# A change to a kernel

A Trainium2 kernel in Tile for eight cores. Each change is traced through the code before it is run; then its result is given, and at the end why.

## The inputs

From the reference program:

~~~python
kernel_name = 'mk_adaln_d1_jaxref_r4_8f7cc7'
_drawn_inputs = setup_float32
def setup_float32(seed: int=0):
    np.random.seed(seed)
    _w = jnp.asarray
    def _L0_attn_setup():
        import jax, jax.numpy as jnp
        import numpy as np
        import math
        DIM = 256
        H = 16
        DK = DIM // H
        SEG = 128
        NN = 2
        DIL = 4
        B, L = (2, 2048)
        def _attn(q, k, v):
            scores = jnp.einsum('bshqd,bshkd->bshqk', q, k) / math.sqrt(q.shape[-1])
            a = jax.nn.softmax(scores, axis=-1)
            return jnp.einsum('bshqk,bshkd->bshqd', a, v)
        key = jax.random.key(0)
        ks = jax.random.split(key, 9)
        scale = 1.0 / math.sqrt(DIM)
        def lin(k):
            return jax.random.normal(k, (DIM, DIM), jnp.float32) * scale
        return {'x': jax.random.normal(ks[0], (B, L, DIM), jnp.float32), 'Wq': lin(ks[1]), 'bq': jnp.zeros((DIM,), jnp.float32), 'Wk': lin(ks[2]), 'bk': jnp.zeros((DIM,), jnp.float32), 'Wv': lin(ks[3]), 'bv': jnp.zeros((DIM,), jnp.float32), 'Wo': lin(ks[4]), 'bo': jnp.zeros((DIM,), jnp.float32)}
    _L0_attn_in = _L0_attn_setup()
    def _L0_ffn_setup():
        import jax, jax.numpy as jnp
        import numpy as np
        B, N, D, E, R, K = (4, 512, 256, 8, 64, 2)
        key = jax.random.key(0)
        ks = jax.random.split(key, 5)
        scale = 0.02
        return {'x': jax.random.normal(ks[0], (B, N, D), dtype=jnp.float32), 'gate_w': jax.random.normal(ks[1], (D, E), dtype=jnp.float32) * scale, 'Wu': jax.random.normal(ks[2], (E, D, R), dtype=jnp.float32) * scale, 'Wv': jax.random.normal(ks[3], (E, D, R), dtype=jnp.float32) * scale, 'Wo': jax.random.normal(ks[4], (E, R, D), dtype=jnp.float32) * scale}
    _L0_ffn_in = _L0_ffn_setup()
    _L0_c = _w((lambda *s: np.random.randn(*s).astype(np.float32) * 0.05)(8, 256))
    _L0_wmod = _w((lambda *s: np.random.randn(*s).astype(np.float32) * 0.05)(256, 6 * 256) * 256 ** (-0.5))
    _d = {'L0_attn_x': _L0_attn_in['x'], 'L0_attn_Wq': _L0_attn_in['Wq'], 'L0_attn_bq': _L0_attn_in['bq'], 'L0_attn_Wk': _L0_attn_in['Wk'], 'L0_attn_bk': _L0_attn_in['bk'], 'L0_attn_Wv': _L0_attn_in['Wv'], 'L0_attn_bv': _L0_attn_in['bv'], 'L0_attn_Wo': _L0_attn_in['Wo'], 'L0_attn_bo': _L0_attn_in['bo'], 'L0_ffn_gate_w': _L0_ffn_in['gate_w'], 'L0_ffn_Wu': _L0_ffn_in['Wu'], 'L0_ffn_Wv': _L0_ffn_in['Wv'], 'L0_ffn_Wo': _L0_ffn_in['Wo'], 'L0_c': _L0_c, 'L0_wmod': _L0_wmod}
    _x0 = _d['L0_attn_x']
    _d['L0_attn_x'] = jax.random.normal(jax.random.fold_in(jax.random.key(0), 1), (8, 2048, 256), dtype=_x0.dtype)
    del _x0
    return _d
def setup_float32(seed=0):
    import zlib
    import numpy as np
    out = dict(_drawn_inputs(seed))
    spreads = {'L0_attn_bq': (0.0, 0.8),
     'L0_attn_bk': (0.0, 0.8),
     'L0_attn_bv': (0.0, 0.1),
     'L0_attn_bo': (0.0, 0.332)}
    factors = {'L0_ffn_gate_w': 8.0, 'L0_ffn_Wu': 8.0, 'L0_ffn_Wv': 8.0, 'L0_ffn_Wo': 8.0}
    for name, (base, spread) in spreads.items():
        noise = np.random.default_rng([zlib.crc32(name.encode()), seed]).standard_normal(out[name].shape)
        drawn = base * np.exp(spread * noise) if base else spread * noise
        out[name] = jnp.asarray(drawn.astype(out[name].dtype))
    for name, factor in factors.items():
        out[name] = (out[name] * factor).astype(out[name].dtype)
    return out
def setup_inputs():
    return {k: jnp.asarray(v).astype(jnp.bfloat16) for k, v in setup_float32(0).items()}
~~~

## The kernel

This version passes the check below. Parts that the changes do not touch are left out, as marked.

~~~python
import ml_dtypes
import numpy as np
import concourse.bass as bass
from concourse import mybir
from concourse.libnrt import (
    PhysicalAddress,
    get_dma_mask_from_physical,
    logical_to_physical_core_id,
)
BF = mybir.dt.bfloat16
F32 = mybir.dt.float32
U32, I32 = mybir.dt.uint32, mybir.dt.int32
ACT = mybir.ActivationFunctionType
ALU = mybir.AluOpType
AX = mybir.AxisListType
ENG = mybir.EngineType
ALL = ("core_a", "core_b", "hbm")
NSEG, NH, DK = 16, 16, 16
OFFS = (-2, 1, -1, 2)
EPS = 1e-5
CHUNKS = ((0, 4), (4, 4), (8, 4), (12, 2), (14, 1), (15, 1))
X2B = 3
EXP_NS = 478
RZ_MIN, RZ_MAX = 2.0 ** -57, 2.0 ** 57
PE_RATE = 1.95
def input_shard_spec():
    return {
        "L0_attn_x": (ALL, None, None),
        "L0_c": (ALL, None),
    }
def kernel(tc, ins, outs):
# ... lines 32 to 34 left out
    V, S, G, T = nc.vector, nc.scalar, nc.gpsimd, nc.tensor
# ... lines 36 to 54 left out
    cst_d = nc.inline_tensor(cst_np, "cst")
    import contextlib
    with contextlib.ExitStack() as ex:
        cp = ex.enter_context(tc.sbuf_pool(name="const", bufs=1))
        wk = ex.enter_context(tc.sbuf_pool(name="work", bufs=2))
        psS = ex.enter_context(tc.psum_pool(name="psS", bufs=4))
        psO = ex.enter_context(tc.psum_pool(name="psO", bufs=2))
        psM = ex.enter_context(tc.psum_pool(name="psM", bufs=2))
        rp = ex.enter_context(tc.tile_pool(name="rp", bufs=1, space=bass.MemoryType.DRAM))
        dr = ex.enter_context(tc.tile_pool(name="dr", bufs=2, space=bass.MemoryType.DRAM))
        def const(shape, dt, name):
            return cp.tile(shape, dt, name=name)
# ... lines 67 to 78 left out
        wof = const([128, 4, 256], BF, "wof")
        cst = const([128, 12], F32, "cst")
        idt = const([128, 2, 128], BF, "idt")
        sel = const([8, 4, 128], BF, "sel")
        gmask = const([24, 3, 8], F32, "gmask")
        ident, ident4 = idt[:, 0], idt[:, 1]
        mE, mO, epsc = cst[:, 0:1], cst[:, 1:2], cst[:, 2:3]
        iota8 = cst[:, 4:12]
        bq, bk, bv, bo_c = (bcols[:, i] for i in range(4))
        wz = const([128, 256], BF, "wz")
        G.memset(wz[:], 0.0)
        pwz = psO.tile([128, 512], F32, name="pwz", tag="O")
        def warm(n, dst=None):
            d = pwz[:, 0:256] if dst is None else dst
            for _ in range(n):
                T.matmul(d, wz[:, 0:128], wz[:, 0:d.shape[-1]], start=True, stop=True)
        warm(16)
        D = nc.sync.dma_start
        wmod_d = ins["L0_wmod"].rearrange("(k p) n -> p k n", p=128)
        def load_x(g):
            D(x_sb[:, g * 4:(g + 1) * 4, :],
              x_d[0, g * 512:(g + 1) * 512, :].rearrange("(t p) c -> p t c", p=128))
        def load_w(t, n):
            D(t[:], ins["L0_attn_" + n].rearrange("(k p) n -> p k n", p=128))
        S.dma_start(c_col[:], ins["L0_c"][0, :].rearrange("(k p) -> p k", p=128))
        S.dma_start(cst[:], cst_d[:])
        load_x(0)
        S.dma_start(wmod[:, :, 0:512], wmod_d[:, :, 0:512])
# ... lines 107 to 128 left out
        D(gmask[:], gm_d[:])
        kT = const([128, 2, 2048], BF, "kT")
        kd = const([128, 2, 19, 2, 32], BF, "kd")
        qEO = const([128, 2, NSEG, 2, 128], BF, "qEO")
        v_sb = const([128, NSEG, NH, 17], BF, "v_sb")
        VD = const([128, NSEG, 4, NH * 17], BF, "VD")
# ... lines 135 to 138 left out
        V.memset(v_sb[:, :, :, 16:17], 1.0)
        def zero_vd(eng, segs):
            for s in segs:
                eng.memset(VD[:, s], 0.0)
                for s_, g in ((0, 0), (0, 2), (1, 0), (14, 3), (15, 1), (15, 3)):
                    if s_ == s:
                        eng.memset(VDh[32 * g:32 * g + 32, s, g, :, 16:17], 1.0)
        zero_vd(G, range(6))
        ec = const([128, 2], F32, "ec")
        rc = const([128, 2], F32, "rc")
        scf = const([128, 2], F32, "scf")
        schl = const([128, 2, 2], BF, "schl")
        schf = const([128, 2, 2], F32, "schf")
        mod = const([128, 12], F32, "mod")
        ca = const([128, 2], F32, "ca")
        cb = const([128, 2], F32, "cb")
        bqkf = const([128, 2, 2], F32, "bqkf")
        bqf, bkf = bqkf[:, 0], bqkf[:, 1]
        S.activation(ec[:], c_col[:], ACT.Exp, scale=-1.0)
        V.tensor_scalar(ec[:], ec[:], 1.0, None, ALU.add)
        V.reciprocal(rc[:], ec[:])
        V.tensor_tensor(scf[:], c_col[:], rc[:], ALU.mult)
        V.tensor_copy(schl[:, :, 0], scf[:])
        V.tensor_tensor(schl[:, :, 1], scf[:], schl[:, :, 0], ALU.subtract)
        def mod_cols(j0, j1):
            pm = psM.tile([128, 512], F32, name="pm", tag="m")
            for j in range(j0, j1):
                for k in range(2):
                    T.matmul(pm[:, 2 * (j - j0):2 * (j - j0) + 2], wmod[:, k, j * 128:(j + 1) * 128], schl[:, k],
                             start=k == 0, stop=k == 1)
            V.tensor_reduce(mod[:, j0:j1], pm[:, 0:2 * (j1 - j0)].rearrange("p (j i) -> p j i", i=2), AX.X, ALU.add)
        mod_cols(0, 4)
        warm(18)
        sa, sb = mod[:, 0:2], mod[:, 6:8]
        V.tensor_scalar(ca[:], mod[:, 2:4], 1.0, None, ALU.add)
        def ln_scale(mv, n, name):
            va = wk.tile([128, n], F32, name=name + "_va")
            rs = wk.tile([128, n], F32, name=name + "_rs")
            nm = wk.tile([128, n], F32, name=name + "_nm")
            V.tensor_scalar(va[:], mv[:, :, 1], EPS, None, ALU.add)
            V.tensor_scalar(rs.bitcast(I32), va.bitcast(I32), -0.5, float(0x5F3759DF), ALU.mult, ALU.add)
            for _ in range(2):
                V.tensor_tensor(nm[:], rs[:], rs[:], ALU.mult)
                V.scalar_tensor_tensor(nm[:], nm[:], -0.5, va[:], ALU.mult, ALU.mult)
                V.scalar_tensor_tensor(rs[:], nm[:], 1.5, rs[:], ALU.add, ALU.mult)
            V.scalar_tensor_tensor(nm[:], mv[:, :, 0], -1.0, rs[:], ALU.mult, ALU.mult)
            return rs, nm
        def ln_apply(eng, src_of, n, mv, name):
            rs, nm = ln_scale(mv, n, name)
            xh = wk.tile([128, n, 256], BF, name=name + "_xh")
            for t in range(n):
                eng.tensor_scalar(xh[:, t], src_of(t), rs[:, t:t + 1], nm[:, t:t + 1], ALU.mult, ALU.add)
            return xh, rs
        def transpose_mod(xh, hT, ct, n, scale, bias, on_act=False):
            pt = psM.tile([128, n * 128], BF, name="pt", tag="m")
            for t in range(n):
                T.transpose(pt[:, t * 128:(t + 1) * 128], xh[:, t, ct * 128:(ct + 1) * 128], ident)
            if on_act:
                S.activation(hT[:, ct], pt[:], ACT.Identity, bias=bias[:, ct:ct + 1], scale=scale[:, ct:ct + 1])
            else:
                V.tensor_scalar(hT[:, ct], pt[:], scale[:, ct:ct + 1], bias[:, ct:ct + 1], ALU.mult, ALU.add)
        clk = dict(pe=0.0, act=0.0, dve=0.0, cols=0)
        def pe(cols):
            clk["pe"] += cols / PE_RATE
            clk["cols"] += cols
        slots = [0.0, 0.0]
        def dve(ns, evac=True):
            clk["dve"] = max(clk["dve"], clk["pe"] + 180) + ns
            if evac:
                slots.append(clk["dve"])
            return max(0.0, clk["dve"] + 150 - clk["pe"])
        def act_evac(ns):
            clk["act"] = max(clk["act"], clk["pe"] + 180) + ns
            slots.append(clk["act"])
        def stats1(g):
            st = wk.tile([128, 4, 6], F32, name="st1")
            mv = wk.tile([128, 4, 2], F32, name="mv1")
            for t in range(4):
                V.bn_stats(st[:, t], x_sb[:, g * 4 + t])
                V.bn_aggr(mv[:, t], st[:, t])
            return mv
        def qkv(g):
            first = g == 0
            mv = stats1(g)
            if not first:
                zero_vd(G, range(4 * g + 2, min(4 * g + 6, NSEG)))
                clk["dve"] += 1640
                yield 2500
            xh, _ = ln_apply(V if first else G, lambda t: x_sb[:, g * 4 + t], 4, mv, "l1")
            yield 5000
            hT = wk.tile([128, 2, 512], BF, name="l1_hT")
            for ct in range(2):
                transpose_mod(xh, hT, ct, 4, ca, sa, on_act=first and ct == 1)
                pe(512)
                d = dve(452)
                if first:
                    warm(5 + 3 * ct)
                if ct == 1:
                    done.add(("t", g))
                yield d if ct else 0
            if first:
                V.tensor_copy(bqkf[:], bcols[:, 0:2])
            def k_part(ct):
                cs = slice(ct * 128, ct * 128 + 128)
                pk = psM.tile([128, 512], F32, name="pk", tag="m")
                for k in range(2):
                    T.matmul(pk[:], wkk[:, k, cs], hT[:, k], start=k == 0, stop=k == 1)
                pe(1024)
                dve(658)
                sl = slice(g * 512, (g + 1) * 512)
                if first:
                    S.activation(kT[:, ct, sl], pk[:], ACT.Identity, bias=bkf[:, ct:ct + 1])
                else:
                    V.tensor_scalar(kT[:, ct, sl], pk[:], bkf[:, ct:ct + 1], None, ALU.add)
                src = kT[:, ct, sl].rearrange("p (n t) -> p n t", t=128)[:, :, 0:128:4]
                eng = V if first else G
                eng.tensor_copy(kd[:, ct, g * 4:g * 4 + 4, 1], src)
                eng.tensor_copy(kd[:, ct, g * 4 + 3:g * 4 + 7, 0], src)
            def q_part(ct):
                cs = slice(ct * 128, ct * 128 + 128)
                pq = psM.tile([128, 512], F32, name="pq", tag="m")
                for k in range(2):
                    T.matmul(pq[:], wq[:, k, cs], hT[:, k], start=k == 0, stop=k == 1)
                pe(1024)
                dve(658)
                dve(526, False)
                qt = wk.tile([128, 4, 128], BF, name="qt")
                V.tensor_scalar(qt[:], pq.rearrange("p (n t) -> p n t", t=128), bqf[:, ct:ct + 1], None, ALU.add)
                eng = V
                eng.tensor_scalar(qEO[:, ct, g * 4:g * 4 + 4, 0], qt[:], mE, None, ALU.mult)
                eng.tensor_scalar(qEO[:, ct, g * 4:g * 4 + 4, 1], qt[:], mO, None, ALU.mult)
            def v_part(t2):
                pv = psM.tile([128, 2, 256], F32, name="pv", tag="m")
                for t in range(2):
                    tt = t2 * 2 + t
                    for k in range(2):
                        T.matmul(pv[:, t], hT[:, k, tt * 128:(tt + 1) * 128], wv[:, k], start=k == 0, stop=k == 1)
                pe(1024)
                s0 = g * 4 + t2 * 2
                S.activation(v_sb[:, s0:s0 + 2, :, 0:16], pv.rearrange("p t (h d) -> p t h d", d=16), ACT.Identity)
                act_evac(478)
            k_part(0)
            yield 300
            q_part(0)
            if first:
                warm(10)
            done.add(("half", g))
            yield 300
            if not first:
                k_part(1)
                yield 300
                q_part(1)
                yield 300
            for t2 in range(2):
                v_part(t2)
                if first:
                    warm(6)
                yield 300
            for gi, off in enumerate(OFFS):
                n0 = max(g * 4, off)
                n1 = min(g * 4 + 4, NSEG + off)
                (S if first and gi % 2 else nc.sync).dma_start(VD[32 * gi:32 * gi + 32, n0 - off:n1 - off, gi, :],
                                                             v_sb[0:128:4, n0:n1].rearrange("p s h d -> p s (h d)"))
            done.add(("v", g))
            if first:
                yield 0
                k_part(1)
                yield 0
                q_part(1)
                warm(8)
            done.add(g)
            yield 300
            for t2 in range(2):
                px = psM.tile([128, 2, 2, 128], BF, name="px", tag="m")
# ... lines 313 to 315 left out
                pe(512)
                s0 = g * 4 + t2 * 2
                S.activation(xT[:, s0:s0 + 2], px[:], ACT.Identity)
                act_evac(478)
                yield 0
        done = set()
        okb = const([128, NSEG, 80], BF, "okb")
        okm = const([128, 1], F32, "okm")
# ... lines 324 to 343 left out
        WG = const([128, 2, 8], F32, "WG")
        gofs = const([128, 4, 16], F32, "gofs")
        def setup():
# ... lines 347 to 350 left out
            for k in range(2):
                for i in range(2):
                    V.tensor_scalar(scb[:, k, i], ones[:], schf[:, k, i:i + 1], None, ALU.mult)
            mod_cols(4, 12)
            V.tensor_scalar(cb[:], mod[:, 8:10], 1.0, None, ALU.add)
            yield dve(700) + 200
            for i, col in enumerate((512, 1280)):
                pg = psM.tile([128, 256], F32, name="pg", tag="m")
# ... lines 359 to 362 left out
                g1 = wk.tile([128, 256], F32, name="g1", bufs=1)
                g2 = wk.tile([128, 256], F32, name="g2", bufs=1)
                g3 = wk.tile([128, 256], F32, name="g3", bufs=1)
# ... lines 366 to 383 left out
            pb = psM.tile([128, 256], F32, name="pb", tag="m")
# ... lines 385 to 392 left out
            pc = psM.tile([128, 64], F32, name="pc", tag="m")
# ... lines 394 to 401 left out
            pw2 = psM.tile([128, 2, 2, 128], BF, name="pw2", tag="m")
# ... lines 403 to 407 left out
            pwg = psM.tile([128, 2, 16], F32, name="pwg", tag="m")
# ... lines 409 to 414 left out
            gsg = wk.tile([128, 2], F32, name="gsg", bufs=1)
            gac = wk.tile([128, 2], F32, name="gac", bufs=1)
            V.tensor_scalar(gsg[:], mod[:, 4:6], 0.0, 2.0, ALU.is_ge, ALU.mult)
            V.tensor_scalar(gac[:], mod[:, 4:6], 0.25, None, ALU.max)
            V.scalar_tensor_tensor(gac[:], mod[:, 4:6], -1.0, gac[:], ALU.mult, ALU.max)
            V.scalar_tensor_tensor(gac[:], gsg[:], 1.0, gac[:], ALU.subtract, ALU.mult)
            yield dve(700) + 200
            pbc = psM.tile([128, 64], F32, name="pbc", tag="m")
# ... lines 423 to 426 left out
            bcol = wk.tile([128, 2, 3], F32, name="bcol", bufs=1)
            V.tensor_copy(bcol[:, :, 1], pbc[:, 0:2])
            V.tensor_tensor(bcol[:, :, 0], bcol[:, :, 1], bvf[:, 1], ALU.add)
            V.tensor_scalar(bcol[:, :, 1], bcol[:, :, 1], 0.25, None, ALU.mult)
            V.tensor_tensor(bcol[:, :, 0:2], bcol[:, :, 0:2], gac.unsqueeze(2).to_broadcast([128, 2, 2]), ALU.mult)
            V.tensor_copy(bcol[:, :, 2], sb)
            bhl = wk.tile([128, 2, 2, 3], BF, name="bhl", bufs=1)
# ... lines 434 to 436 left out
            pg6 = psM.tile([128, 64], F32, name="pg6", tag="m")
            for k in range(2):
                T.matmul(pg6[0:24, 0:6], Gx[:, k], bhl[:, k].rearrange("p i v -> p (i v)"), start=k == 0, stop=k == 1)
            e3 = wk.tile([24, 3], F32, name="e3", bufs=1)
            V.tensor_reduce(e3[:], pg6[0:24, 0:6].rearrange("p (i v) -> p v i", i=2), AX.X, ALU.add)
            r3 = wk.tile([24, 2, 3, 8], BF, name="r3", bufs=1)
            rf = wk.tile([24, 3, 8], F32, name="rf", bufs=1)
# ... lines 444 to 447 left out
            pgc = psM.tile([128, 64], F32, name="pgc", tag="m")
            for i in range(2):
                T.matmul(pgc[:, 0:24], ones[0:24, :], r3[:, i].rearrange("p v e -> p (v e)"), start=i == 0, stop=i == 1)
            go = wk.tile([128, 24], F32, name="go", bufs=1)
# ... lines 452 to 454 left out
            V.tensor_copy(gofs[:, 3, 0:8], go[:, 16:24])
            done.add("setup")
            yield dve(700) + 200
        def scores(s, ct, rg):
            Sp = psS.tile([128, 2, 256], F32, name="Sp", tag="S")
            rows = slice(32 * rg, 32 * rg + 32)
            q = qEO[rows, ct, s].rearrange("p e t -> p (e t)")
            T.matmul(Sp[:, 0], kT[rows, ct, s * 128:(s + 1) * 128], q, start=True, stop=True)
            T.matmul(Sp[:, 1], kd[rows, ct, s + 1:s + 3].rearrange("p a b t -> p (a b t)"), q,
                     start=True, stop=True)
            return Sp
        def probs(Sp):
            P = wk.tile([128, 2, 2, 128], BF, name="P", bufs=6)
            S.activation(P.rearrange("p c e t -> p (c e t)"), Sp.rearrange("p c t -> p (c t)"), ACT.Exp, scale=0.25)
            return P
        def values(O, s, ct, half, r, P):
            for e in range(2):
                j = 2 * r + e
                h = ct * 8 + half * 4 + j
                T.matmul(O[:, j * 85:j * 85 + 17], P[:, 0, e], v_sb[:, s, h, :], start=True, stop=True)
                T.matmul(O[:, j * 85 + 17:j * 85 + 85], P[:, 1, e],
                         VD[:, s, :, h * 17:(h + 1) * 17], start=True, stop=True)
        def check_z(s):
            z = rzs.pop(s).rearrange("p u g -> p (u g)")
            zc = wk.tile([128, 80], F32, name="zc")
            G.tensor_scalar(zc[:], z, RZ_MIN, RZ_MAX, ALU.max, ALU.min)
            G.tensor_tensor(zc[:], zc[:], z, ALU.subtract)
            G.tensor_scalar(okb[:, s], zc[:], 0.0, None, ALU.is_equal)
        def normalize(O, rz, ct, half, On):
            V.reciprocal(rz, O[:, 0:340].rearrange("p (g d) -> p g d", d=17)[:, :, 16])
            h0 = (ct * 8 + half * 4) * 16
            V.tensor_tensor(
                On[:, :, h0:h0 + 64].rearrange("p g (j d) -> p j g d", d=16),
                O[:, 0:340].rearrange("p (j g d) -> p j g d", j=4, d=17)[:, :, :, 0:16],
                rz.rearrange("p (j g) -> p j g", j=4).unsqueeze(3).to_broadcast([128, 4, 5, 16]),
                ALU.mult)
        def seg_post(s, On, ch):
            while "setup" not in done:
                yield 1000
            t = s - ch["s0"]
            nv = sum(0 <= s + o < NSEG for o in OFFS)
            xb = wk.tile([128, 256], F32, name="xb")
            G.tensor_tensor(xb[:], x_sb[:, s], brow[nv][:], ALU.add)
            pa = psM.tile([128, 2, 128], F32, name="pa", tag="m")
            aT = wk.tile([128, 2, 128], BF, name="aT")
            for ct in range(2):
                for gi in range(5):
                    T.matmul(pa[:, ct], On[:, gi, ct * 128:(ct + 1) * 128], ident if gi == 0 else ident4,
                             start=gi == 0, stop=gi == 4)
                pe(640)
            V.tensor_copy(aT[:], pa[:])
            yield dve(331)
            py = psM.tile([128, 272], F32, name="py", tag="m")
            for ct in range(2):
                T.matmul(py[:], aT[:, ct], wo2[:, ct], start=ct == 0, stop=False)
            for ct in range(2):
                T.matmul(py[:, 256:272], xT[:, s, ct], Gx[:, ct, 0:16], start=False, stop=ct == 1)
            V.tensor_tensor(ch["x2"][:, t], py[:, 0:256], xb[:], ALU.add)
            V.tensor_tensor(ch["Lg"][:, t], py[:, 256:272], gofs[:, nv - 2], ALU.add)
            st = wk.tile([128, 6], F32, name="st2")
            V.bn_stats(st[:], ch["x2"][:, t])
            V.bn_aggr(ch["mv"][:, t], st[:])
            pe(600)
            dve(420)
            dve(410, False)
            yield 0
            if t == ch["n"] - 1:
                ch["ready"] = True
                if "out" not in ch:
                    add(ffn(ch), 3)
        def ffn(ch):
            while "out" not in ch and (pre or 2 <= ch["i"] < 4 and not CH[ch["i"] - 2].get("fin")):
                yield 300
            pre.append(ch)
            yield from ffn_pre(ch)
            pre.clear()
            if not ch["last"]:
                yield 4000
            n = ch["n"]
            ot = wk.tile([128, n, 256], BF, name="ot")
            for t0 in range(0, n, 2):
                yield from ffn_up(ch, t0, min(2, n - t0))
                yield from ffn_down(ch, t0, min(2, n - t0), ot)
            if "out" in ch:
                D(ch["out"][ch["s0"] * 128:(ch["s0"] + n) * 128, :].rearrange("(t p) c -> p t c", p=128), ot[:])
            else:
                send(ch, ot)
            ch["fin"] = True
            yield 0
        pre = []
        def ffn_pre(ch):
            n, x2, last = ch["n"], ch["x2"], ch["last"]
            E = V if last else G
            yield 1200
            xh, rs = ln_apply(E, lambda t: x2[:, t], n, ch["mv"], "l2")
            Lg = ch["Lg"]
            L = wk.tile([128, n, 8], F32, name="L")
# ... lines 552 to 554 left out
            m8 = wk.tile([128, n, 8], F32, name="m8")
            i8 = wk.tile([128, n, 8], U32, name="i8")
            for t in range(n):
                V.max(m8[:, t], L[:, t])
                V.max_index(i8[:, t], m8[:, t], L[:, t])
            fi = wk.tile([128, n, 2], F32, name="fi")
            V.tensor_copy(fi[:], i8[:, :, 0:2])
            w01 = wk.tile([128, 2, n], F32, name="w01")
            dd = wk.tile([128, n], F32, name="dd")
            V.tensor_tensor(dd[:], m8[:, :, 1], m8[:, :, 0], ALU.subtract)
            clk["dve"] += 350 + 155 * n
            if not last:
                yield 1500 + 1000 * n
            hT = wk.tile([128, 2, n * 128], BF, name="l2_hT" + ch["own"], bufs=1 if ch["own"] else 2)
            ch["hT"] = hT
            for ct in range(2):
                transpose_mod(xh, hT, ct, n, cb, sb)
                pe(n * 128)
                d = dve(113 * n + 100)
                yield d if ct else 0
            S.activation(dd[:], dd[:], ACT.Exp)
            V.tensor_scalar(w01[:, 1], dd[:], 1.0, None, ALU.add)
            V.reciprocal(w01[:, 0], w01[:, 1])
            V.tensor_tensor(w01[:, 1], w01[:, 0], dd[:], ALU.mult)
            wsel = wk.tile([128, 2, n, 8], F32, name="wsel")
# ... lines 580 to 584 left out
            wg = wk.tile([128, n, 8], BF, name="wg")
            E.tensor_tensor(wg[:], wsel[:, 0], wsel[:, 1], ALU.add)
            clk["dve"] += 400
            if not last:
                yield 3000
            pw = psM.tile([8, n * 128], BF, name="pw", tag="m")
            for t in range(n):
                T.transpose(pw[:, t * 128:(t + 1) * 128], wg[:, t], ident)
            wT = wk.tile([8, n * 128], BF, name="wT" + ch["own"], bufs=1 if ch["own"] else 2)
            ch["wT"] = wT
            V.tensor_copy(wT[:], pw[:])
            wb = wk.tile([128, 4, n * 128], BF, name="wb" + ch["own"], bufs=1 if ch["own"] else 2)
            ch["wb"] = wb
            pe(n * 128)
            yield dve(331)
            if last:
                for t in range(n):
                    pwb = psM.tile([128, 4, 128], F32, name="pwb", tag="m")
                    for m in range(4):
                        T.matmul(pwb[:, m], sel[:, m], wT[:, t * 128:(t + 1) * 128], start=True, stop=True)
                    pe(512)
                    act_evac(478)
                    S.activation(wb[:, :, t * 128:(t + 1) * 128], pwb[:], ACT.Identity)
                    yield 0
            else:
                wd = dr.tile([8, n * 128], BF, name="wd")
                D(wd[:], wT[:])
                for e in range(2):
                    D(wb[e * 64:(e + 1) * 64],
                      wd.rearrange("(m e) t -> e m t", e=2)[e].partition_broadcast(64))
        def ffn_up(ch, t0, nt):
            hT, wb = ch["hT"], ch["wb"]
            sT = wk.tile([128, 4, 256], BF, name="sT")
            ch["sT"] = sT
            w = nt * 128
            cs = slice(t0 * 128, t0 * 128 + w)
            for m in range(4):
                pu = psM.tile([128, 2, 256], F32, name="pu", tag="m")
                for i, wt in enumerate((wu, wvf)):
                    for k in range(2):
                        T.matmul(pu[:, i, 0:w], wt[:, k, 2 * m:2 * m + 2].rearrange("p e r -> p (e r)"),
                                 hT[:, k, cs], start=k == 0, stop=k == 1)
                th = wk.tile([128, 256], F32, name="th")
                S.activation(th[:, 0:w], pu[:, 0, 0:w], ACT.Tanh, scale=0.5)
                a = wk.tile([128, 256], BF, name="sa")
                b = wk.tile([128, 256], BF, name="sb")
                pe(4 * w)
                V.scalar_tensor_tensor(a[:, 0:w], th[:, 0:w], 1.0, pu[:, 0, 0:w], ALU.add, ALU.mult)
                V.tensor_tensor(b[:, 0:w], a[:, 0:w], pu[:, 1, 0:w], ALU.mult)
                (G if m % 2 and not ch["last"] else V).tensor_tensor(sT[:, m, 0:w], b[:, 0:w], wb[:, m, cs], ALU.mult)
                clk["act"] = max(clk["act"], clk["pe"] + 180) + 20 + w
                clk["dve"] = max(clk["dve"], clk["act"] + 100) + 2.7 * w
                slots.append(clk["dve"])
                yield 0
        def ffn_down(ch, t0, nt, ot):
            for t in range(nt):
                po = psM.tile([128, 256], F32, name="po", tag="m")
                for m in range(4):
                    T.matmul(po[:], ch["sT"][:, m, t * 128:(t + 1) * 128], wof2[:, m], start=m == 0, stop=m == 3)
                pe(1024)
                dve(335)
                V.tensor_tensor(ot[:, t0 + t], po[:], ch["x2"][:, t0 + t], ALU.add)
                yield 0
        def out_view(b0, b1, s0, n):
            return out[b0:b1, s0 * 128:(s0 + n) * 128, :].rearrange("b (t p) c -> p b t c", p=128)
        def gather(rs, rv, src, own, peers, dst):
            for arm in tc.SwitchCoreId([ENG.Pool], n=128):
# ... lines 652 to 655 left out
                if r == 0:
# ... lines 657 to 662 left out
                    G.dma_start(peers, rv[1:8])
                else:
                    pa = PhysicalAddress.from_phys(root, node_id=arm.node_id_4)
                    cc.remote_dma(dst(rv[r]), src, remote_sem=rs, pid=pa.pnc, routing_id=pa.rid,
                                  dma_engine_mask=get_dma_mask_from_physical(me, root))
        def send(ch, ot):
            s0, n = ch["s0"], ch["n"]
            gather(cc.sems[ch["i"]], ch["recv"], ot[:], (out_view(0, 1, s0, n), ot[:].unsqueeze(1)),
                   out[1:8, s0 * 128:(s0 + n) * 128, :], lambda t: t.rearrange("(t p) c -> p t c", p=128))
        def send_all(otF):
            gather(cc.sems[len(CH) + 1], recvF, otF[:], (out[0], otF[:]), out[1:8], lambda t: t)
        CH = []
        for i, (s0, n) in enumerate(CHUNKS):
            CH.append(dict(i=i, s0=s0, n=n, last=i == len(CHUNKS) - 1, ready=False,
                           own=str(i) if i >= 4 else "",
                           recv=rp.tile([8, n * 128, 256], BF, name=f"recv{i}"),
                           Lg=const([128, n, 16], F32, f"Lg{i}"),
                           mv=const([128, n, 2], F32, f"mv2_{i}")))
        by_seg = {c["s0"] + t: c for c in CH for t in range(c["n"])}
        recvF = rp.tile([8, NSEG * 128, 256], BF, name="recvF")
        shared = [c["recv"][:] for c in CH] + [recvF[:], fall[:]]
        cc = ex.enter_context(tc.collective(replica_groups=[list(range(8))],
                                            shared_outs=shared, sems=len(CH) + 2))
        cc.wait_entry_barrier(synchronizes=shared)
        sched = contextlib.ExitStack()
        sched.enter_context(tc.manual_schedule(engines={ENG.Activation, ENG.PE}))
        tasks = []
        def add(gen, prio, delay=0.0):
            tasks.append([clk["pe"] + delay, gen, prio])
            tasks.sort(key=lambda t: t[2])
        def step(now=None):
            if now is not None and slots[-2] + 60 > now:
                return False
            for tk in list(tasks):
                if now is None or tk[0] <= now:
                    try:
                        d = next(tk[1])
                        tk[0] = clk["pe"] + d
                        return True
                    except StopIteration:
                        tasks.remove(tk)
            return False
        def fill(until):
            while clk["pe"] < until:
                if not step(clk["pe"]):
                    clk["pe"] = min(clk["pe"] + 80, until)
        def drain(until=lambda: not tasks):
            for _ in range(2000):
                if until():
                    return
                if not step(clk["pe"]):
                    clk["pe"] += 50
            raise RuntimeError("the task list made no progress")
        def run(gen):
            for _ in gen:
                pass
# ... lines 719 to 723 left out
        next(q1)
        while ("half", 0) not in done:
            next(q0)
        UNITS = [(s, ct, half) for s in range(NSEG) for ct in range(2) for half in range(2)]
        Sps = {}
        def run_flags():
            V.tensor_reduce(okm[:], okb.rearrange("p s g -> p (s g)"), AX.X, ALU.min)
            pf = psM.tile([128, 2], F32, name="pf", tag="m")
            T.matmul(pf[:, 0:1], onesf[:], okm[:], start=True, stop=True)
            V.tensor_copy(fl[:], pf[:, 0:1])
            cc.remote_dma_broadcast_einops(fall[:], fl[:], remote_sem=cc.sems[len(CH)], repeat="R p f -> S p R f")
        def do_scores(u):
            s, ct, half = UNITS[u]
            if ct == 1 and s == 0:
                drain(lambda: 0 in done)
            if s % 4 == 2 and s < 14:
                drain(lambda: s // 4 + 1 in done)
            Sps[u] = [scores(s, ct, 2 * half + r) for r in range(2)]
            pe(512)
            clk["s"] = clk["pe"]
        do_scores(0)
        clk["act"] = clk["pe"] + 300
        while ("v", 0) not in done:
            next(q0)
        add(q0, 1)
        add(q1, 1)
        add(setup(), 2)
        On, rzs = {}, {}
        pend = None
        o_done = [0.0, 0.0]
        def finish(u):
            s, ct, half, O, P = pend
            values(O, s, ct, half, 1, P)
            pe(320)
            normalize(O, rzs[s][:, 2 * ct + half], ct, half, On[s])
            clk["dve"] = max(clk["dve"], clk["pe"] + 200) + 500
            o_done.append(clk["dve"])
            if (ct, half) == (1, 1):
                check_z(s)
                add(seg_post(s, On.pop(s), by_seg[s]), 0, max(0.0, clk["dve"] + 200 - clk["pe"]))
        for u, (s, ct, half) in enumerate(UNITS):
            if (ct, half) == (0, 0):
                On[s] = wk.tile([128, 5, 256], BF, name="On", bufs=4)
                rzs[s] = wk.tile([128, 4, 20], F32, name="rzs", bufs=2)
                if s == by_seg[s]["s0"]:
                    c = by_seg[s]
                    c["x2"] = wk.tile([128, c["n"], 256], F32, name="x2" + c["own"], bufs=1 if c["own"] else X2B)
                if s in (2, 6):
                    add(qkv(s // 4 + 2), 1)
            if u == 14:
                drain(lambda: "setup" in done)
            clk["act"] = max(clk["act"], clk["s"] + 100)
            Pa = probs(Sps[u][0])
            clk["act"] += EXP_NS
            a_done = clk["act"]
            Pc = probs(Sps[u][1])
            clk["act"] += EXP_NS
            b_done = clk["act"]
            if pend is not None:
                finish(u)
            if u + 1 < len(UNITS):
                do_scores(u + 1)
            fill(max(a_done + 180, o_done[-2 if u > 1 else -1] + 150))
            if u == 0:
                while ("t", 1) not in done:
                    if step(clk["pe"]):
                        warm(4)
                    else:
                        clk["pe"] += 100
            Ot = psO.tile([128, 512], F32, name="O", tag="O")
            values(Ot, s, ct, half, 0, Pa)
            pe(320)
            pend = (s, ct, half, Ot, Pc)
            fill(b_done + 150)
        finish(len(UNITS))
        drain(lambda: CH[-1]["ready"])
        run_flags()
        drain()
        cc.wait_inc(cc.sems[len(CH)], 16, acquire=[fall[:]])
        V.tensor_reduce(fmin[:, 0:1], fall.rearrange("p r f -> p (r f)"), AX.X, ALU.min)
        V.tensor_scalar(flag[:], fmin[0:1, 0:1], 127.5, None, ALU.is_lt)
        sched.close()
        def probs_max(s, ct, rg):
            rows = slice(32 * rg, 32 * rg + 32)
            P = wk.tile([128, 2, 2, 128], BF, name="P", bufs=6)
            Sm = psS.tile([128, 2, 256], F32, name="Sm", tag="S")
            for e in range(2):
                q = qEO[rows, ct, s, e]
                T.matmul(Sm[:, e, 0:128], q, kT[rows, ct, s * 128:(s + 1) * 128], start=True, stop=True)
                T.matmul(Sm[:, e, 128:256], q, kd[rows, ct, s + 1:s + 3].rearrange("p a b t -> p (a b t)"),
                         start=True, stop=True)
            mx = wk.tile([128, 2, 5], F32, name="mx")
            V.tensor_reduce(mx[:, :, 0], Sm[:, :, 0:128], AX.X, ALU.max)
            V.tensor_reduce(mx[:, :, 1:5], Sm[:, :, 128:256].rearrange("p e (g t) -> p e g t", t=32), AX.X, ALU.max)
            Sd = wk.tile([128, 2, 256], F32, name="Sd", tag="l1_xh")
            V.tensor_tensor(Sd[:, :, 0:128], Sm[:, :, 0:128], mx[:, :, 0:1].to_broadcast([128, 2, 128]), ALU.subtract)
# ... lines 820 to 822 left out
            Pq = wk.tile([128, 2, 256], BF, name="Pq", tag="qt")
            S.activation(Pq[:], Sd[:], ACT.Exp, scale=0.25)
            pt = psM.tile([128, 2, 2, 128], BF, name="ptP", tag="m")
            for e in range(2):
# ... lines 827 to 831 left out
        with tc.If(fv != 0):
            otF = rp.tile([NSEG * 128, 256], BF, name="otF")
            for ch in CH:
                ch["x2"] = wk.tile([128, ch["n"], 256], F32, name="x2" + ch["own"], bufs=1 if ch["own"] else X2B)
                ch["last"] = True
                ch["out"] = otF
                for s in range(ch["s0"], ch["s0"] + ch["n"]):
                    Os = wk.tile([128, 5, 256], BF, name="On", bufs=4)
                    rzr = wk.tile([128, 4, 20], F32, name="rzs", bufs=2)
                    for ct in range(2):
                        for half in range(2):
                            Ot = psO.tile([128, 512], F32, name="O", tag="O")
# ... lines 844 to 846 left out
                    run(seg_post(s, Os, ch))
                run(ffn(ch))
            send_all(otF)
~~~

## The check

Each version is built for the chip and then run in the instruction-level simulator with its race detector on. The run must end, and the outputs must be finite and agree with the reference within bounds. A version can fail by a data race, a semaphore race, a deadlock, NaN or inf, wrong values, a read of memory that it has not written, or a refusal by the build. The simulator fills memory that was never written with NaN and refuses most reads of bytes that still belong to an earlier tile. Tile gives a tile its slot at its first write; tiles of one tag take their slots in the order in which the code first writes them, while other ready work may be reordered; a deadlock over slots is found when the kernel is built.

## Change 1, to the kernel above

~~~diff
--- before.py
+++ after.py
@@ -153,6 +153,7 @@
         ca = const([128, 2], F32, "ca")
         cb = const([128, 2], F32, "cb")
         bqkf = const([128, 2, 2], F32, "bqkf")
+        bqm = const([128, 2, 2], F32, "bqm")
         bqf, bkf = bqkf[:, 0], bqkf[:, 1]
         S.activation(ec[:], c_col[:], ACT.Exp, scale=-1.0)
         V.tensor_scalar(ec[:], ec[:], 1.0, None, ALU.add)
@@ -198,9 +199,11 @@
             else:
                 V.tensor_scalar(hT[:, ct], pt[:], scale[:, ct:ct + 1], bias[:, ct:ct + 1], ALU.mult, ALU.add)
         clk = dict(pe=0.0, act=0.0, dve=0.0, cols=0)
-        def pe(cols):
-            clk["pe"] += cols / PE_RATE
-            clk["cols"] += cols
+        tick = {}
+        def pe(cols, weight=None):
+            n = int(clk["pe"] / 3413)
+            tick[n] = tick.get(n, 0) + (cols if weight is None else weight)
+            clk["pe"] += cols / (1.95 if n < 3 or tick.get(n - 1, 0) >= 3060 else 1.2)
         slots = [0.0, 0.0]
         def dve(ns, evac=True):
             clk["dve"] = max(clk["dve"], clk["pe"] + 180) + ns
@@ -222,7 +225,7 @@
             mv = stats1(g)
             if not first:
                 zero_vd(G, range(4 * g + 2, min(4 * g + 6, NSEG)))
-                clk["dve"] += 1640
+                dve(2300, False)
                 yield 2500
             xh, _ = ln_apply(V if first else G, lambda t: x_sb[:, g * 4 + t], 4, mv, "l1")
             yield 5000
@@ -238,18 +241,17 @@
                 yield d if ct else 0
             if first:
                 V.tensor_copy(bqkf[:], bcols[:, 0:2])
+                for ct in range(2):
+                    V.tensor_scalar(bqm[:, ct], cst[:, 0:2], bqf[:, ct:ct + 1], None, ALU.mult)
             def k_part(ct):
                 cs = slice(ct * 128, ct * 128 + 128)
                 pk = psM.tile([128, 512], F32, name="pk", tag="m")
                 for k in range(2):
                     T.matmul(pk[:], wkk[:, k, cs], hT[:, k], start=k == 0, stop=k == 1)
                 pe(1024)
-                dve(658)
+                act_evac(571)
                 sl = slice(g * 512, (g + 1) * 512)
-                if first:
-                    S.activation(kT[:, ct, sl], pk[:], ACT.Identity, bias=bkf[:, ct:ct + 1])
-                else:
-                    V.tensor_scalar(kT[:, ct, sl], pk[:], bkf[:, ct:ct + 1], None, ALU.add)
+                S.activation(kT[:, ct, sl], pk[:], ACT.Identity, bias=bkf[:, ct:ct + 1])
                 src = kT[:, ct, sl].rearrange("p (n t) -> p n t", t=128)[:, :, 0:128:4]
                 eng = V if first else G
                 eng.tensor_copy(kd[:, ct, g * 4:g * 4 + 4, 1], src)
@@ -260,13 +262,18 @@
                 for k in range(2):
                     T.matmul(pq[:], wq[:, k, cs], hT[:, k], start=k == 0, stop=k == 1)
                 pe(1024)
-                dve(658)
-                dve(526, False)
-                qt = wk.tile([128, 4, 128], BF, name="qt")
-                V.tensor_scalar(qt[:], pq.rearrange("p (n t) -> p n t", t=128), bqf[:, ct:ct + 1], None, ALU.add)
-                eng = V
-                eng.tensor_scalar(qEO[:, ct, g * 4:g * 4 + 4, 0], qt[:], mE, None, ALU.mult)
-                eng.tensor_scalar(qEO[:, ct, g * 4:g * 4 + 4, 1], qt[:], mO, None, ALU.mult)
+                if first:
+                    dve(658)
+                    dve(526, False)
+                    qt = wk.tile([128, 4, 128], BF, name="qt")
+                    V.tensor_scalar(qt[:], pq.rearrange("p (n t) -> p n t", t=128), bqf[:, ct:ct + 1], None, ALU.add)
+                    V.tensor_scalar(qEO[:, ct, g * 4:g * 4 + 4, 0], qt[:], mE, None, ALU.mult)
+                    V.tensor_scalar(qEO[:, ct, g * 4:g * 4 + 4, 1], qt[:], mO, None, ALU.mult)
+                else:
+                    act_evac(1142)
+                    for e in range(2):
+                        S.activation(qEO[:, ct, g * 4:g * 4 + 4, e], pq.rearrange("p (n t) -> p n t", t=128),
+                                     ACT.Identity, bias=bqm[:, ct, e:e + 1], scale=cst[:, e:e + 1])
             def v_part(t2):
                 pv = psM.tile([128, 2, 256], F32, name="pv", tag="m")
                 for t in range(2):
@@ -502,8 +509,10 @@
                     T.matmul(pa[:, ct], On[:, gi, ct * 128:(ct + 1) * 128], ident if gi == 0 else ident4,
                              start=gi == 0, stop=gi == 4)
                 pe(640)
-            V.tensor_copy(aT[:], pa[:])
-            yield dve(331)
+            S.activation(aT[:], pa[:], ACT.Identity)
+            done.add(("post", s))
+            act_evac(265)
+            yield max(0.0, clk["act"] + 150 - clk["pe"])
             py = psM.tile([128, 272], F32, name="py", tag="m")
             for ct in range(2):
                 T.matmul(py[:], aT[:, ct], wo2[:, ct], start=ct == 0, stop=False)
@@ -521,13 +530,15 @@
             if t == ch["n"] - 1:
                 ch["ready"] = True
                 if "out" not in ch:
-                    add(ffn(ch), 3)
+                    add(ffn(ch), 1)
         def ffn(ch):
             while "out" not in ch and (pre or 2 <= ch["i"] < 4 and not CH[ch["i"] - 2].get("fin")):
                 yield 300
             pre.append(ch)
             yield from ffn_pre(ch)
             pre.clear()
+            if ch is CH[-1] and "out" not in ch:
+                run_flags()
             if not ch["last"]:
                 yield 4000
             n = ch["n"]
@@ -562,7 +573,7 @@
             w01 = wk.tile([128, 2, n], F32, name="w01")
             dd = wk.tile([128, n], F32, name="dd")
             V.tensor_tensor(dd[:], m8[:, :, 1], m8[:, :, 0], ALU.subtract)
-            clk["dve"] += 350 + 155 * n
+            clk["dve"] += 1000 + 155 * n
             if not last:
                 yield 1500 + 1000 * n
             hT = wk.tile([128, 2, n * 128], BF, name="l2_hT" + ch["own"], bufs=1 if ch["own"] else 2)
@@ -631,9 +642,9 @@
                 pe(4 * w)
                 V.scalar_tensor_tensor(a[:, 0:w], th[:, 0:w], 1.0, pu[:, 0, 0:w], ALU.add, ALU.mult)
                 V.tensor_tensor(b[:, 0:w], a[:, 0:w], pu[:, 1, 0:w], ALU.mult)
-                (G if m % 2 and not ch["last"] else V).tensor_tensor(sT[:, m, 0:w], b[:, 0:w], wb[:, m, cs], ALU.mult)
+                (V if ch["last"] else G).tensor_tensor(sT[:, m, 0:w], b[:, 0:w], wb[:, m, cs], ALU.mult)
                 clk["act"] = max(clk["act"], clk["pe"] + 180) + 20 + w
-                clk["dve"] = max(clk["dve"], clk["act"] + 100) + 2.7 * w
+                clk["dve"] = max(clk["dve"], clk["act"] + 100) + 2.4 * w
                 slots.append(clk["dve"])
                 yield 0
         def ffn_down(ch, t0, nt, ot):
@@ -689,13 +700,16 @@
         tasks = []
         def add(gen, prio, delay=0.0):
             tasks.append([clk["pe"] + delay, gen, prio])
-            tasks.sort(key=lambda t: t[2])
+            tasks.sort(key=lambda t: t[2] > 0)
         def step(now=None):
             if now is not None and slots[-2] + 60 > now:
                 return False
             for tk in list(tasks):
                 if now is None or tk[0] <= now:
                     try:
+                        if tk[2]:
+                            tasks.remove(tk)
+                            tasks.append(tk)
                         d = next(tk[1])
                         tk[0] = clk["pe"] + d
                         return True
@@ -739,7 +753,7 @@
             if s % 4 == 2 and s < 14:
                 drain(lambda: s // 4 + 1 in done)
             Sps[u] = [scores(s, ct, 2 * half + r) for r in range(2)]
-            pe(512)
+            pe(512, 256)
             clk["s"] = clk["pe"]
         do_scores(0)
         clk["act"] = clk["pe"] + 300
@@ -747,28 +761,32 @@
             next(q0)
         add(q0, 1)
         add(q1, 1)
-        add(setup(), 2)
+        add(setup(), 1)
         On, rzs = {}, {}
         pend = None
         o_done = [0.0, 0.0]
         def finish(u):
             s, ct, half, O, P = pend
             values(O, s, ct, half, 1, P)
-            pe(320)
+            pe(320, 170)
             normalize(O, rzs[s][:, 2 * ct + half], ct, half, On[s])
-            clk["dve"] = max(clk["dve"], clk["pe"] + 200) + 500
+            clk["dve"] = max(clk["dve"], clk["pe"] + 200) + 592
             o_done.append(clk["dve"])
             if (ct, half) == (1, 1):
                 check_z(s)
                 add(seg_post(s, On.pop(s), by_seg[s]), 0, max(0.0, clk["dve"] + 200 - clk["pe"]))
         for u, (s, ct, half) in enumerate(UNITS):
             if (ct, half) == (0, 0):
+                if s >= 4:
+                    drain(lambda: ("post", s - 4) in done)
+                if s == CH[3]["s0"]:
+                    drain(lambda: CH[0].get("fin"))
                 On[s] = wk.tile([128, 5, 256], BF, name="On", bufs=4)
                 rzs[s] = wk.tile([128, 4, 20], F32, name="rzs", bufs=2)
                 if s == by_seg[s]["s0"]:
                     c = by_seg[s]
                     c["x2"] = wk.tile([128, c["n"], 256], F32, name="x2" + c["own"], bufs=1 if c["own"] else X2B)
-                if s in (2, 6):
+                if s in (1, 5):
                     add(qkv(s // 4 + 2), 1)
             if u == 14:
                 drain(lambda: "setup" in done)
@@ -792,12 +810,11 @@
                         clk["pe"] += 100
             Ot = psO.tile([128, 512], F32, name="O", tag="O")
             values(Ot, s, ct, half, 0, Pa)
-            pe(320)
+            pe(320, 170)
             pend = (s, ct, half, Ot, Pc)
             fill(b_done + 150)
         finish(len(UNITS))
         drain(lambda: CH[-1]["ready"])
-        run_flags()
         drain()
         cc.wait_inc(cc.sems[len(CH)], 16, acquire=[fall[:]])
         V.tensor_reduce(fmin[:, 0:1], fall.rearrange("p r f -> p (r f)"), AX.X, ALU.min)
~~~

### Trace

1. The hunks, in order.
- `bqm` is a new const, [128,2,2] F32, 16 bytes per partition.
- `pe` gets a rate model and `tick`: host numbers only.
- The `qkv` clock charge becomes `dve(2300, False)`.
- Under `first`, `bqm` is filled from `cst[:, 0:2]` and `bqf`.
- `k_part` always evacuates `pk` (tag m) on ACT into `kT`.
- `q_part` for g > 0 writes `qEO` by two ACT activations and no longer uses `qt`.
- `seg_post` evacuates `pa` on ACT into `aT` and adds `("post", s)`.
- `ffn` is added at prio 1. `run_flags` moves into the last chunk's `ffn`.
- The `sT` multiply goes to GpSimd for every m unless `last`. Clock constants change.
- `add`/`step`: prio 0 stays first, all others rotate.
- `setup` goes to prio 1; weights are added in `pe`.
- New drains on `("post", s-4)` and on `CH[0]` "fin" at s = 12. `qkv(2)`/`qkv(3)` are added at s = 1 and 5.

2. Who writes `bqm` before a read? q0 runs the two `tensor_scalar` calls before its first `k_part`. Before the main loop q1 gets two `next` calls, which stop at `yield 2500` and at `yield 5000`, and q0 then goes on to `("half", 0)`. Every `first == False` reader is therefore later in the code. The shapes are [128,2] out, [128,2] in and an F32 [128,1] scalar. The dependency is tracked by tile.

3. Is the new q arithmetic equal? ACT computes func(scale*in + bias): pq*mE + bq*mE, against (pq+bq)*mE before. For 0/1 masks the only difference is the place of one bf16 rounding, which commutes with the mask. Scale and bias as [128,1] pointers are legal according to the Trainium skill's ScalarE page. `qEO` gets [128,4,128] from a [128,4,128] view of one 2 KiB bank. Each g covers both e and four segments, so nothing is left unwritten.

4. ACT reading `pk` and `pa`, writing bf16 to SBUF: legal. GpSimd's sT multiply has `b` and `wb` as inputs, both SBUF, so the ban on PSUM is respected. `pu` is still read only by ACT and V.

5. Does an earlier `qkv(2)` collide in slots? `l1_hT` has 2 slots. q2's needs q0's released; `do_scores(2)`, in u = 1, drains until `0 in done`, which follows q0's last hT read. `("t", 1)` is forced at u = 0, so q1's first write precedes q2's. q3 enters at s = 5 and needs q1's slot; `1 in done` is drained before s = 2 scores. `zero_vd` for g = 2 touches segments 10..13 and for g = 3 touches 14, 15. q1's VD DMAs reach 2..9 at most, q2's 6..13. Disjoint where order matters.

6. Could `seg_post` read `xT[:, s]` before the `px` step writes it? For g = 1, `done.add(1)` is reached before s = 2 scores and one more q1 turn is needed before seg 4 posts, which is after s = 5 begins. Groups 2 and 3 are drained at s = 6 and 10, before their segments 8 and 12. For g = 0, q0 needs two more turns while `setup` takes many turns of the same rotation. Covered.

7. On slots (4): On[4] at u = 16 reuses On[0]. `drain(lambda: ("post", s - 4) in done)` puts the PE reads of On[0] ahead in PE order. For s = 15 it is On[11]. The drain can progress: `setup` is drained at u = 14. x2 slots (3): chunk 3 at s = 12 waits for chunk 0's "fin", and ffn(0) has been in the list since segment 3. Pending unit 47 has no bearing on those tasks. These two drains remove possible cycles under fixed PE/ACT order.

8. Now that `aT` (2 slots) is written in fixed ACT order, can three posts be open? aT(2) on ACT would wait for the py(0) matmul, later in PE order. A cycle can close with values or a single m-tile that ACT evacuates between. Post 0 resumes at its evacuation end + 150; post 2 may start only when `slots[-2] + 60 <= now`, a window of about 90 ns. Its own two `pe(640)` calls then advance the clock by 656 ns at rate 1.95, so post 0 is ready and is first in the prio-0 list. A small residual risk in clock values that cannot be computed fully here.

9. Rotation of `ffn` tasks: `sT`, `sb`, `sa`, `th` have 2 slots. `sT` lives across yields. Two ffns in the up phase hold two sT tiles; A's downs release its tile before A's next up. Three at once would be dangerous: the third's multiply waits, holds `b` tiles, then `pu`, then PE stops. Can three meet? ffn(2) needs CH[0] "fin" and ffn(3) needs CH[1] "fin", so among 0..3 at most two. Chunks 4 and 5 are held only by `pre`.

10. Model times for the tail. Let T3 be the end of pre(3). ffn(3) goes up at T3 + 4 µs. pre(4) lasts about 1200 + 2500 + 3000 plus steps, so it ends near T3 + 7.5; pre(5) then takes about 2.5 µs, with ups from T3 + 10. ffn(4) goes up near T3 + 11.5. ffn(3) has six steps of roughly 0.7 µs; ffn(2) began at least 8 µs before T3 + 4 and has twelve. Both should be finished when 4 and 5 overlap. At most two meet, on estimates and not on a guard.

11. ffn_pre temporaries (`L`, `m8`, `w01`, `xh`) are kept to one user by `pre`. `wb`, `wT`, `l2_hT` for chunks 2, 3 reuse chunks 0, 1, which are "fin".

12. `run_flags` earlier: `okb[:, 15]` is written by `check_z(15)` in `finish`, before `seg_post(15)` is even added, so the reduction has all 16 segments. The function is defined before the call. The guard `"out" not in ch` keeps it out of the fallback, so the semaphore `cc.sems[len(CH)]` gets one broadcast per core, and `wait_inc(..., 16)` still follows the final `drain()`. `pf` is consumed at once by V.

13. `step`: remove then append precedes `next`; on StopIteration `tasks.remove(tk)` finds it. `list(tasks)` makes the iteration safe. Parts of setup, ffn_pre, gather, qkv and probs_max are left out; whether setup holds an m tile across a yield is not shown.

14. Weighing: no race, legality or value fault follows from the printed lines. The riskiest new access is ACT's write of `aT` and the reuse of On behind it, closed for On by the `("post", s - 4)` drain. The remaining danger is a slot deadlock from the rotation (steps 8, 9), which the estimated times keep away. A pass is expected.

Verdict before the run: it passes the check (chance of passing: 77 in 100).

### Result

The version passed the check.

## Why change 1 passed

A near version deadlocked:

~~~text
concourse.bass_interp.DeadlockException: Deadlock detected!
Tile xb_1897 (needed by I-1898, InstTensorTensor from kernel.py::504) is waiting for a slot of tag 'xb' (without tag= or offset=, a tile's tag is its name) of pool 'work' (bufs=2); all of that tag's slots are held by xb_1857, xb_1872.
Tile On_1778 (needed by I-1814, InstTensorTensor from kernel.py::493) is waiting for a slot of tag 'On' (without tag= or offset=, a tile's tag is its name) of pool 'work' (bufs=4); all of that tag's slots are held by On_1299, On_1501, On_1597, On_1687.
[cut]
~~~

From that version to this one:

~~~diff
--- before.py
+++ after.py
@@ -511,4 +511,5 @@
                 pe(640)
             S.activation(aT[:], pa[:], ACT.Identity)
+            done.add(("post", s))
             act_evac(265)
             yield max(0.0, clk["act"] + 150 - clk["pe"])
@@ -777,4 +778,8 @@
         for u, (s, ct, half) in enumerate(UNITS):
             if (ct, half) == (0, 0):
+                if s >= 4:
+                    drain(lambda: ("post", s - 4) in done)
+                if s == CH[3]["s0"]:
+                    drain(lambda: CH[0].get("fin"))
                 On[s] = wk.tile([128, 5, 256], BF, name="On", bufs=4)
                 rzs[s] = wk.tile([128, 4, 20], F32, name="rzs", bufs=2)
~~~

In the near version a fifth `On` tile (`On_1778`, bufs=4) waited while `On_1299`, `On_1501`, `On_1597` and `On_1687` held the slots. A slot frees only after `seg_post`'s `T.matmul(pa[:, ct], On[:, gi, ...` has run. `tc.manual_schedule` fixes PE and ACT order to code order, so if those matmuls are emitted behind later `values` calls, the following happens. `normalize` cannot write the new `On`, its `psO` tile stays held (two slots), the later `values` stop on PE, and the matmuls that would free the old tile stand behind them. `xb_1897` waiting behind `xb_1857` and `xb_1872` is likely the same stall seen on GpSimd, since `xb` is freed by the `ch["x2"]` add that follows `py`. The message does not print the whole cycle.

The passing version emits `done.add(("post", s))` after the `pa` reads and runs `drain(lambda: ("post", s - 4) in done)` before `On[s]` is created, from s = 4 on. The reads of the old tile are then ahead in PE order. `drain(lambda: CH[0].get("fin"))` at s = 12 does the same for the three `x2` slots: chunk 3 takes chunk 0's. The two drains were added together, so no run shows either one alone; the message names `On`, which only the first concerns. The deciding rule, slots in first-write order with fixed engine order, comes from the check's text and the code.

On a chip. No chip run of this version is shown, and a pass in the simulator leaves that open.

The trace in hindsight. The forecast was right, and step 7 decided it: On[4] at u = 16 takes On[0]'s slot, and the `("post", s - 4)` drain closes it. Step 2 (what lines around `next(q1)` do), step 3 (that `mE` and `mO` are 0/1 masks), step 5 (`px` not reading `hT`) and step 6 (how many turns `setup` takes) rest partly on left-out lines. Steps 8 and 10 rest on the host clock's estimates. The recounts agree: 2 × 640 / 1.95 = 656, 1200 + 2500 + 3000 = 6700, six and twelve steps. The pass settles the doubts of steps 8 and 9 for this build: neither `aT` nor `sT` closed a slot cycle.

To carry over. When a change reorders generator tasks under a fixed PE and ACT order, check for each rotating tag that the last reads of the tile bufs back are emitted before the new tile's first write, and find the line that forces it rather than a clock estimate.
